# A change to a kernel

A Trainium2 kernel in raw Bass. Each change is traced through the code before it is run; then its result is given, and at the end why.

## The inputs

From the reference program:

~~~python
kernel_name = 'mk_prb_d2_jaxref_r8_2366e5'
~~~

The reference program's inputs, by name, type and shape:

~~~text
L0_attn_x: float32 [2, 1024, 128]
L0_attn_in_proj_w: float32 [512, 128]
L0_attn_A_log: float32 [256, 16]
L0_attn_B_mat: float32 [256, 16]
L0_attn_C_mat: float32 [256, 16]
L0_attn_out_proj_w: float32 [128, 256]
L0_attn_ln_w: float32 [128]
L0_attn_ln_b: float32 [128]
L0_ffn_gate_w: float32 [128, 8]
L0_ffn_sh_gate: float32 [128, 256]
L0_ffn_sh_up: float32 [128, 256]
L0_ffn_sh_down: float32 [256, 128]
L0_ffn_rt_gate: float32 [8, 128, 256]
L0_ffn_rt_up: float32 [8, 128, 256]
L0_ffn_rt_down: float32 [8, 256, 128]
L1_attn_Wq: float32 [128, 128]
L1_attn_bq: float32 [128]
L1_attn_Wk: float32 [128, 128]
L1_attn_bk: float32 [128]
L1_attn_Wv: float32 [128, 128]
L1_attn_bv: float32 [128]
L1_attn_Wp: float32 [128, 128]
L1_attn_bp: float32 [128]
L1_attn_bias_table: float32 [249, 16]
L1_attn_temperature: float32 [1]
L1_ffn_gate_w: float32 [64, 128]
L1_ffn_gate_bias: float32 [64]
L1_ffn_Wg: float32 [64, 88, 128]
L1_ffn_Wu: float32 [64, 88, 128]
L1_ffn_Wd: float32 [64, 128, 88]
L1_ffn_Sg: float32 [176, 128]
L1_ffn_Su: float32 [176, 128]
L1_ffn_Sd: float32 [128, 176]
~~~

## The kernel

This version passes the check below. Parts that the changes do not touch are left out, as marked.

~~~python
import concourse.bass as bass
from concourse import mybir
from contextlib import ExitStack
# ... lines 4 to 9 stand in the diff
X = mybir.AxisListType.X
P = 128
BATCH, LEN, DIM = 2, 1024, 128
TOK = BATCH * LEN
TILES = TOK // P
# ... lines 15 to 30 left out
HEADS, HD = 16, 8
QT = LEN // P
UNITS = HEADS * BATCH
PARTS_Q = (0, 0, 1, 1, 0, 2)
PARTS_K = (0, 1, 0, 1, 2, 0)
# ... lines 36 to 42 stand in the diff
FREE_TURNS = 3
TURN = 8
assert MT == 2 * TURN * (2 * TURNS - FREE_TURNS - 1)
SLOTS = MT + 8
KEY = 32768.0
def build(nc, A):
    ctx = ExitStack()
    with ctx:
        def sb(name, shape, dt=F32):
            return ctx.enter_context(nc.sbuf_tensor(name, shape, dt))
        def sem(name):
            return ctx.enter_context(nc.semaphore(name))
        ident = sb("ident", [P, P])
# ... lines 56 to 58 left out
        resid = sb("resid", [P, TILES, DIM])
        xnT = sb("xnT", [P, TOK])
        xsT = sb("xsT", [P, TOK])
# ... lines 62 to 84 left out
        w_gu = sb("w_gu", [P, 2 * I0])
# ... lines 86 to 90 left out
        stat = sb("stat", [P, 4, TILES])
# ... lines 92 to 106 left out
        def table():
# ... lines 108 to 115 left out
        parts = [carve(TOK // 2).bitcast(BF16) for _ in range(6)]
# ... lines 117 to 119 left out
        att = xnT[:, :].rearrange("p (t d) -> p t d", t=TILES)
# ... lines 121 to 124 left out
        inv, bqi, zero = small[:, 21:22], small[:, 22:23], small[:, 23:24]
# ... lines 126 to 129 left out
        slots = sb("slots", [P, TILES, TOPK], U32)
        w8 = sb("w8", [P, TILES, TOPK])
# ... lines 132 to 134 left out
        V = sb("V", [P, TILES, HEADS, HD + 1])
        nm = sb("nm", [P, UNITS, QT])
# ... lines 137 to 144 stand in the diff
        m_x, m_y = (act[:, k, :].rearrange("p (b a d) -> p b a d", b=2, a=2) for k in range(2))
        m_gu = sb("m_gu", [P, 2, 2, 2 * I1])
        m_dn = w_gu[:, :].rearrange("p (b a d) -> p b a d", b=2, a=2)
        m_xT = [w[:, :, :].rearrange("p a n -> p (a n)") for w in (w_dn, w_out)]
        m_th = zeros[:, :].rearrange("p (b n) -> p b n", b=2)
# ... lines 150 to 159 stand in the diff
        d_ys = nc.dram_tensor("d_ys", (MT * P, DIM), F32).ap()
        psum = ctx.enter_context(nc.psum_tensor("psum", [P, 8 * 512], F32))
        bank = [psum[:, i * 512:(i + 1) * 512] for i in range(8)]
# ... lines 163 to 189 left out
        mask_ready = sem("mask_ready"); rank_psum = sem("rank_psum"); slots_ready = sem("slots_ready")
        exp_ready = sem("exp_ready"); etab_psum = sem("etab_psum"); etab_ready = sem("etab_ready"); w8_ready = sem("w8_ready")
# ... lines 192 to 202 stand in the diff
        my_psum = sem("my_psum"); my_ready = sem("my_ready"); my_out = [sem(f"my_out{k}") for k in range(2)]
        y_in = [sem(f"y_in{k}") for k in range(2)]; y_used = sem("y_used"); fin_ready = sem("fin_ready"); attT_psum = sem("attT_psum"); attT_ready = sem("attT_ready")
# ... lines 205 to 209 left out
        def _(sp):
            for k in range(4):
                sp.dma_start(resid[:, 4 * k:4 * k + 4, :], A["x"][4 * k * P:4 * (k + 1) * P].rearrange("(t p) d -> p t d", p=P)).then_inc(s_x, 16)
            for dst, name in ((ident, "ident"), (iota8, "iota8"), (lnwb, "lnwb"), (w_gate0, "w_gate0")):
                sp.dma_start(dst[:, :], A[name]).then_inc(s_const, 16)
            sp.dma_start(ABC[:, :, :], A["abc"]).then_inc(s_const, 16)
            sp.dma_start(small[:, 0:21], A["small"]).then_inc(s_const, 16)
            sp.dma_start(w_in, A["w_in"]).then_inc(s_w, 16)
            sp.dma_start(w_out[:, :, :], A["w_out"]).then_inc(s_w, 16)
            sp.dma_start(w_gu[:, :], A["w_gu0"][0]).then_inc(wgu_in, 16)
            sp.dma_start(w_dn[:, :, :], A["w_dn0"][0]).then_inc(wdn_in, 16)
# ... lines 221 to 231 left out
            for dst, name in ((w_q, "w_q"), (w_k, "w_k"), (w_v, "w_v"), (bv_t, "bv_t"), (strict, "strict"), (ones, "ones"),
                              (w_gate1, "w_gate1"), (gbias, "gbias"), (w_sh, "w_sh")):
                sp.dma_start(dst, A[name]).then_inc(l1_w, 16)
            sp.dma_start(w_shd[0:I1, :, :], A["w_shd"]).then_inc(l1_w, 16)
            sp.dma_start(w_p[:, :], A["w_p"]).then_inc(l1_p, 16)
            sp.dma_start(bp_t, A["bp_t"]).then_inc(l1_p, 16)
            for k, (done, count) in {0: (part_ready, 1), 3: (part_ready, 2), 1: (part_ready, 3), 4: (part_ready, 4),
                                     2: (rest_step, 3), 5: (rest_step, 4)}.items():
                sp.wait_ge(done, count)
                sp.dma_start(d_parts[k], parts[k]).then_inc(parts_out, 16)
# ... lines 242 to 245 left out
            for side, (stack, groups) in enumerate(((Qs, PARTS_Q), (Ks, PARTS_K))):
                for g, part in enumerate(groups):
                    sp.dma_start(stack[8 * g:8 * g + 8, 0:UNITS * LEN].rearrange("d (h n) -> d h n", h=HEADS),
                                 d_parts[3 * side + part].rearrange("(h d) n -> d h n", d=HD)).then_inc(stacked, 16)
            sp.dma_start(Qs[MAXROW:64, 0:UNITS * LEN], A["fill_q"][0:16]).then_inc(stacked, 16)
# ... lines 251 to 266 stand in the diff
                sp.dma_start(m_x[:, buf, :, :], d_xs[bass.ds(j * PW, PW)].rearrange("(a p) d -> p a d", a=2)).then_inc(mx_in[buf], 16)
            def load_gu(experts, buf):
                for a in range(2):
                    sp.dma_start(m_gu[:, buf, a, :], A["w_gu1"][experts[a]].rearrange("a p n -> p (a n)")).then_inc(mgu_in[buf], 16)
            def load_dn(experts, buf):
                for a in range(2):
                    sp.dma_start(m_dn[0:I1, buf, a, :], A["w_dn1"][experts[a]].rearrange("a p n -> p (a n)")).then_inc(mdn_in[buf], 16)
            def experts(j):
                return [expert(2 * j + a) for a in range(2)]
            def pair_loads(it, i):
                j = TURN * it + i
                e_gu, e_dn = experts(j + 3), experts(j + 2)
                sp.wait_ge(mxT_psum, j + 3)
# ... lines 280 to 282 left out
                sp.wait_ge(my_psum, j + 1)
                load_dn(e_dn, i % 2)
                sp.wait_ge(my_ready, j + 2)
                sp.dma_start(d_ys[bass.ds(j * PW, PW)].rearrange("(a p) d -> p a d", a=2), m_y[:, i % 2, :, :]).then_inc(my_out[i % 2], 16)
# ... lines 287 to 290 left out
            sp.wait_ge(scattered, 16 * TILES * TOPK)
# ... lines 292 to 294 left out
            sp.wait_ge(mxT_psum, 1)
            load_x(2, 0)
            sp.wait_ge(mxT_psum, 2)
            load_x(3, 1)
            e2 = experts(2)
            sp.wait_ge(mgu_psum, 1)
# ... lines 301 to 308 stand in the diff
                sp.dma_start(d_nm[k].rearrange("c p n -> p c n"), nmT[k][:, :, :]).then_inc(nm_out, 16)
            sp.wait_ge(nm_out, 48)
# ... lines 311 to 318 stand in the diff
                sp.wait_ge(fin_ready, k + 1)
                sp.dma_start(A["out"][4 * k * P:4 * (k + 1) * P].rearrange("(t p) d -> p t d", p=P), resid[:, 4 * k:4 * k + 4, :]).then_inc(s_out, 16)
            sp.wait_ge(s_out, 64)
            for k in range(2):
                sp.wait_ge(mx_in[k], 16 * (MT // 4 + 2))
                sp.wait_ge(mgu_in[k], 32 * (MT // 4 + 2 - k))
                sp.wait_ge(mdn_in[k], 32 * (MT // 4 + 1))
        @block.gpsimd
        def _(pool):
# ... lines 328 to 373 left out
            pool.memset(V[:, :, :, HD:HD + 1], 1.0).then_inc(v_ones, 1)
            pool.memset(zero, 0.0).then_inc(v_ones, 1)
# ... lines 376 to 380 left out
            pool.tensor_tensor(resid[:, :, :], resid[:, :, :], bp_t.unsqueeze(1).broadcast_to([P, TILES, DIM]), ALU.add).then_inc(bp_added, 1)
            def rest(n, out, whole, part):
                pool.wait_ge(part_ready, n)
                pool.tensor_tensor(out, whole, part, ALU.subtract).then_inc(rest_step, 1)
            rest(1, qf, qf, parts[0])
            rest(2, kf, kf, parts[3])
            for c in range(CHUNKS):
                pool.wait_ge(sgu_evac, c + 1)
                if c:
                    pool.wait_ge(sdn_psum, c)
# ... lines 391 to 411 stand in the diff
            rows = [(t, k) for t in range(TILES) for k in range(TOPK)]
            def dispatch(count):
                for _ in range(min(count, len(rows))):
# ... lines 415 to 427 stand in the diff
                pool.tensor_tensor(m_h[0:I1, k2, :], m_th[0:I1, k2, :], m_u[0:I1, k2, :], ALU.mult).then_inc(ma_ready, 1)
# ... lines 429 to 452 stand in the diff
                sc.wait_ge(var_ready, k + 1)
                sc.activation(stat[:, 2, :], stat[:, 1, :], ACT.Sqrt).then_inc(std_ready, 1)
            for g in range(TILES // TB):
                sc.wait_ge(xnT_psum, g + 1)
                sc.activation(xnT[:, g * 512:(g + 1) * 512], bank[g % 2][:, :], ACT.Copy).then_inc(xnT_ready, 1)
            sc.wait_ge(logit_psum, 1)
            sc.activation(logit[:, :, :], bank[7][:, 0:TILES * E0], ACT.Copy).then_inc(logit_ready, 1)
# ... lines 460 to 530 left out
            sc.activation(parts[0], qf, ACT.Copy).then_inc(part_ready, 1)
            sc.activation(parts[3], kf, ACT.Copy).then_inc(part_ready, 1)
            for c in range(CHUNKS):
                if c:
                    sc.wait_ge(sact_ready, c)
                for m in range(2):
                    sc.wait_ge(sgu_psum, 2 * c + m + 1)
                    sc.activation(silu_g[0:I1, m, :], bank[m][0:I1, :], ACT.Silu)
                    last = sc.activation(up[0:I1, m, :], bank[2 + m][0:I1, :], ACT.Copy)
                last.then_inc(sgu_evac, 1)
            sc.wait_ge(rest_step, 1)
            sc.activation(parts[1], qf, ACT.Copy).then_inc(part_ready, 1)
            sc.wait_ge(rest_step, 2)
# ... lines 544 to 550 stand in the diff
                sc.activation(m_u[0:I1, k2, :], bank[6][0:I1, PW:2 * PW], ACT.Copy, scale=2.0).then_inc(mth_ready, 1)
            sc.wait_ge(stacked, 16 * 16)
# ... lines 553 to 555 left out
            with sc.Fori(0, TURNS - FREE_TURNS) as it:
                for i in range(TURN):
                    j = TURN * it + i
                    x_copy(j + 2, i % 2)
# ... lines 560 to 579 stand in the diff
            for g in range(TILES // TB):
                sc.wait_ge(attT_psum, g + 1)
                sc.activation(attT[:, g * 512:(g + 1) * 512], bank[g % 2], ACT.Copy).then_inc(attT_ready, 1)
        @block.tensor
        def _(pe):
# ... lines 585 to 634 left out
            def contract(w, i, d):
                step, scan = (f_step, scan_f) if d == 0 else (b_step, scan_b)
# ... lines 637 to 725 left out
            for c in range(2):
                last = pe.matmul(bank[0][0:1, c * P:(c + 1) * P], exp_of[:, c:c + 1], ident[:, :], start=True, stop=True)
# ... lines 728 to 730 left out
            pe.wait_ge(etab_ready, 1)
            pe.wait_ge(slots_ready, 1)
# ... lines 733 to 739 stand in the diff
                for m in range(2):
                    for a in range(2):
# ... lines 742 to 758 stand in the diff
                for k in range(4):
                    u = 4 * hp + k
                    for q in range(QT):
                        pair = bank[2 * (q % 2):2 * (q % 2) + 2]
                        pe.wait_ge(pair_free, 32 * hp + 8 * k + q + 1)
                        queries = Qs[0:KROWS, bass.ds(u * LEN + q * P, P)]
                        for a in range(2):
                            biased = a == 1 and q < 2
                            last = pe.matmul(pair[a], queries, Ks[0:KROWS, bass.ds(u * LEN + a * 512, 512)], start=True, stop=not biased)
# ... lines 768 to 785 stand in the diff
            for c in range(2):
                last = pe.transpose(bank[0][:, c * P:(c + 1) * P], nm[:, 16 * c:16 * c + 16, :].rearrange("p u q -> p (u q)"), ident[:, :])
            last.then_inc(nmT_psum, 1)
            def keys_scores(u, k, g):
                qh, kp = g // 4, g % 4
                for a in range(2):
                    kt = 2 * kp + a
                    out = bank[2 * (g % 2) + a]
                    biased = g == 3
# ... lines 795 to 804 stand in the diff
                    for g in range(8):
                        G = 32 * hp + 8 * k + g
                        pe.wait_ge(p_ready, G + 1)
                        if g == 1 and k % 2 == 0:
# ... lines 809 to 835 stand in the diff
            keys_scores(0, 0, 1)
            with pe.Fori(0, TURNS - 1) as hp:
                attend(hp, hp + TURNS - FREE_TURNS)
            attend(TURNS - 1, None)
            pe.wait_ge(att_ready, 4 * TURNS + 1)
# ... lines 841 to 848 left out
        def _(dve):
            steps = [0]
            def link(ins):
                steps[0] += 1
                ins.then_inc(ln_step, 1)
                dve.wait_ge(ln_step, steps[0])
# ... lines 855 to 960 left out
            flat = lambda a: a.rearrange("p t e -> p (t e)")
# ... lines 962 to 1039 left out
            dve.tensor_scalar(slots[:, :, :], etop[:, :, :], -1.0, KEY, ALU.mult, ALU.add).then_inc(slots_ready, 1)
# ... lines 1041 to 1043 left out
            dve.tensor_scalar(exp_of[:, :], exp_of[:, :], float(E1 - 1), None, ALU.min).then_inc(exp_ready, 1)
            for t in range(TILES):
                link(dve.tensor_tensor(cmp8, key[:, t, :].unsqueeze(1).broadcast_to([P, 8, E1]),
                                       etop[:, t, :].unsqueeze(2).broadcast_to([P, 8, E1]), ALU.is_equal))
                link(dve.tensor_tensor(cmp8b, cmp8, rw[:, t, :].unsqueeze(1).broadcast_to([P, 8, E1]), ALU.mult))
                link(dve.tensor_reduce(w8[:, t, :], cmp8b, X, ALU.add))
            dve.wait_ge(etab_psum, 1)
# ... lines 1051 to 1057 stand in the diff
                for k in range(4):
                    for q in range(QT):
                        n = 32 * hp + 8 * k + q
                        dve.wait_ge(sq_psum, n + 1)
                        dve.tensor_reduce(nm[:, bass.ds(4 * hp + k, 1), q:q + 1], psum[:, 1024 * (q % 2):1024 * (q % 2) + 1024].rearrange("p (a n) -> p a n", a=1),
# ... lines 1063 to 1120 stand in the diff
            for g in range(TILES // TB):
# ... lines 1122 to 1128 stand in the diff
    from concourse.bass_utils import run_bass_kernel_spmd
    import ml_dtypes
    def t(a):
        return np.ascontiguousarray(a)
    i = {k: np.asarray(v) for k, v in inputs.items()}
# ... lines 1134 to 1138 left out
    arrays = {
        "x": i["L0_attn_x"].reshape(TOK, DIM),
        "ident": np.eye(P, dtype=np.float32),
        "iota8": np.tile(np.arange(8, dtype=np.float32), (P, 1)),
        "lnwb": np.stack([i["L0_attn_ln_w"], i["L0_attn_ln_b"]], 1),
        "w_gate0": i["L0_ffn_gate_w"],
        "abc": np.stack([halves(i["L0_attn_A_log"]), halves(i["L0_attn_B_mat"]), halves(i["L0_attn_C_mat"])], 1),
        "w_in": i["L0_attn_in_proj_w"].T,
        "w_out": i["L0_attn_out_proj_w"].T.reshape(2, P, DIM).transpose(1, 0, 2),
        "w_gu0": np.stack(gu),
        "w_dn0": np.stack([d.reshape(2, P, DIM).transpose(1, 0, 2) for d in dn]),
# ... lines 1150 to 1161 stand in the diff
                                 np.tile(table[BIASED], (P, 1))], 1),
        "w_q": i["L1_attn_Wq"], "w_k": i["L1_attn_Wk"], "w_v": i["L1_attn_Wv"], "w_p": i["L1_attn_Wp"],
        "bv_t": np.tile(i["L1_attn_bv"], (P, 1)), "bp_t": np.tile(i["L1_attn_bp"], (P, 1)),
        "strict": np.triu(np.ones((P, P), np.float32), 1), "ones": np.ones((P, P), np.float32),
        "w_gate1": i["L1_ffn_gate_w"].T, "gbias": np.tile(i["L1_ffn_gate_bias"], (P, 1)),
        "w_sh": np.concatenate([i["L1_ffn_Sg"].T, i["L1_ffn_Su"].T], 1),
# ... lines 1168 to 1174 stand in the diff
    arrays = {k: t(v) for k, v in arrays.items()}
    nc = bacc.Bacc("TRN2", target_bir_lowering=False, num_devices=1)
    A = {k: nc.dram_tensor("in_" + k, v.shape, mybir.dt.from_np(v.dtype), kind="ExternalInput").ap() for k, v in arrays.items()}
    A["out"] = nc.dram_tensor("out", (TOK, DIM), F32, kind="ExternalOutput").ap()
    build(nc, A)
    r = run_bass_kernel_spmd(nc, [{"in_" + k: v for k, v in arrays.items()}], core_ids=[0])
    return r.results[0]["out"].reshape(BATCH, LEN, DIM)
~~~

## The check

Each version is built for the chip and then run in the instruction-level simulator with its race detector on. The run must end, and the outputs must be finite and agree with the reference within bounds. A version can fail by a data race, a semaphore race, a deadlock, NaN or inf, wrong values, a read of memory that it has not written, or a refusal by the build. The simulator fills memory that was never written with NaN and refuses most reads of bytes that still belong to an earlier tile.

## Change 1, to the kernel above

~~~diff
--- before.py
+++ after.py
@@ -4,6 +4,7 @@
 import numpy as np
 F32 = mybir.dt.float32
 BF16 = mybir.dt.bfloat16
+F16 = mybir.dt.float16
 U32 = mybir.dt.uint32
 ALU = mybir.AluOpType
 ACT = mybir.ActivationFunctionType
@@ -36,7 +37,9 @@
 KROWS = 65
 MAXROW = 8 * len(PARTS_Q)
 BIASED = 248
-CORNER = 2 * P
+CORNER = 3 * P
+STRIPS = ((0, 2 * P), (2 * P, P))
+P_SCALE = 8 * float(np.log(2.0))
 E1, I1, TOPK, GROUPS, TOPG = 64, 88, 8, 8, 4
 MT = TOK * TOPK // P + E1
 TURNS = HEADS // 2
@@ -137,8 +140,8 @@
         nmT = [sb(f"nmT{k}", [P, 2, P], BF16) for k in range(3)]
         nmr = xnT[:, 0:2 * P].rearrange("p (c n) -> p c n", c=2)
         rec = sb("rec", [P, QT, 4])
-        corner_f = sb("corner_f", [P, 2, 2 * CORNER + 1])
-        corner_p = sb("corner_p", [P, 2, 3, 2 * CORNER], BF16)
+        corner_f = sb("corner_f", [P, CORNER + 1])
+        corner_p = sb("corner_p", [P, 2, 3, CORNER], BF16)
         identb = sb("identb", [P, P], BF16)
         Pt = [silu_g, up]
         PW = 2 * P
@@ -150,10 +153,17 @@
         tail = arena[:, 2 * UNITS * U32W:34304]
         m_u = tail[:, 0:2 * PW].rearrange("p (b n) -> p b n", b=2)
         m_h = tail[:, 4 * PW:6 * PW].rearrange("p (b n) -> p b n", b=2)
-        ybuf = [tail[:, 0:TOPK * DIM].rearrange("p (k d) -> p k d", k=TOPK),
-                act[:, :, :].rearrange("p a n -> p (a n)").rearrange("p (k d) -> p k d", k=TOPK)]
+        ybuf = [[m_gu[:, :, :, :].rearrange("p b a n -> p (b a n)")[:, k * DIM:(k + 1) * DIM] for k in range(5)] +
+                [w_gu[:, k * DIM:(k + 1) * DIM] for k in range(3)],
+                [act[:, :, :].rearrange("p a n -> p (a n)")[:, k * DIM:(k + 1) * DIM] for k in range(8)]]
         OT = xsT[:, 0:LEN]
-        Vh = [xsT[:, LEN + 144 * k:LEN + 144 * (k + 1)].rearrange("p (t d) -> p t d", t=TILES) for k in range(2)]
+        VW = 3 * (HD + 1)
+        Vh = [xsT[:, LEN + 216 * k:LEN + 216 * (k + 1)].bitcast(BF16).rearrange("p (t d) -> p t d", t=TILES) for k in range(2)]
+        v_rest = nm[:, :, :].rearrange("p u q -> p (u q)")[:, 0:TILES * (HD + 1)].rearrange("p (t d) -> p t d", t=TILES)
+        v_sum = [sb(f"v_sum{k}", [P, 4, 4, HD + 1]) for k in range(2)]
+        p_hi_a = sb("p_hi_a", [P, 512])
+        p_hi = [a.bitcast(F16).rearrange("p (a n) -> p a n", a=2) for a in (p_hi_a[:, :], xsT[:, LEN + 512:2 * LEN])]
+        p_lo = [tail[:, 512 * k:512 * (k + 1)].bitcast(F16).rearrange("p (a n) -> p a n", a=2) for k in range(2)]
         d_parts = nc.dram_tensor("d_parts", (6, P, TOK), BF16).ap()
         d_nm = nc.dram_tensor("d_nm", (3, 2, P, P), BF16).ap()
         d_xs = nc.dram_tensor("d_xs", (SLOTS * P, DIM), F32).ap()
@@ -192,11 +202,12 @@
         scattered = sem("scattered"); bp_added = sem("bp_added")
         sgu_psum = sem("sgu_psum"); sgu_evac = sem("sgu_evac"); sact_ready = sem("sact_ready")
         sdn_psum = sem("sdn_psum"); sdn_added = sem("sdn_added")
-        corner_in = [sem(f"corner_in{k}") for k in range(2)]; corner_step = sem("corner_step")
+        corner_in = sem("corner_in"); corner_step = sem("corner_step")
         sq_psum = sem("sq_psum"); max_ready = sem("max_ready"); nmT_psum = sem("nmT_psum"); nmT_ready = sem("nmT_ready")
         nm_out = sem("nm_out"); nm_in = sem("nm_in")
-        st_psum = sem("st_psum"); p_ready = sem("p_ready"); p_free = sem("p_free"); pair_free = sem("pair_free"); att_ready = sem("att_ready")
-        acc_free = sem("acc_free"); v_head = sem("v_head"); OT_psum = sem("OT_psum")
+        st_psum = sem("st_psum"); p_ready = sem("p_ready"); pv_done = sem("pv_done"); hi0_ready = sem("hi0_ready"); hi1_ready = sem("hi1_ready")
+        lo0_ready = sem("lo0_ready"); lo1_ready = sem("lo1_ready"); v_step = sem("v_step"); OT_read = sem("OT_read"); pair_free = sem("pair_free"); att_ready = sem("att_ready")
+        acc_free = sem("acc_free"); OT_psum = sem("OT_psum")
         rec_ready = sem("rec_ready")
         mx_in, mgu_in, mdn_in = ([sem(f"{n}_in{k}") for k in range(2)] for n in ("mx", "mgu", "mdn")); mxT_psum = sem("mxT_psum"); mxT_ready = sem("mxT_ready"); mgu_psum = sem("mgu_psum"); mth_ready = sem("mth_ready")
         ma_step = sem("ma_step"); ma_ready = sem("ma_ready")
@@ -251,16 +262,17 @@
             sp.dma_start(Qs[64:65, 0:UNITS * LEN], A["fill_q"][15:16]).then_inc(stacked, 16)
             sp.dma_start(Ks[MAXROW:64, 0:UNITS * LEN], A["fill_k"][0:16]).then_inc(stacked, 16)
             sp.dma_start(Ks[64:65, 0:UNITS * LEN], A["fill_k"][15:16]).then_inc(stacked, 16)
-            def load_corner(n, buf):
-                sp.dma_start(corner_f[:, buf, :], A["corners"][bass.ds(n, 1)].rearrange("a p n -> p (a n)")).then_inc(corner_in[buf], 16)
-            for k in range(2):
-                load_corner(k, k)
-            def next_corner(n, buf):
-                sp.wait_ge(corner_step, 6 * (n + 1))
-                load_corner(n + 2, buf)
+            def load_corner(n):
+                sp.dma_start(corner_f[:, :], A["corners"][bass.ds(n, 1)].rearrange("a p n -> p (a n)")).then_inc(corner_in, 16)
+            def next_corner(n):
+                sp.wait_ge(corner_step, 6 * (n + 2))
+                load_corner(n + 2)
+            load_corner(0)
+            sp.wait_ge(corner_step, 6)
+            load_corner(1)
             with sp.Fori(0, FREE_TURNS) as hp:
                 for k in range(2):
-                    next_corner(2 * hp + k, k)
+                    next_corner(2 * hp + k)
             def expert(j):
                 return bass.ds(sp.value_load(etab[0:1, bass.ds(j, 1)], min_val=0, max_val=E1 - 1), 1)
             def load_x(j, buf):
@@ -301,8 +313,8 @@
             load_gu(e2, 0)
             with sp.Fori(0, TURNS - FREE_TURNS) as it:
                 for i in range(TURN):
-                    if i % 4 == 0:
-                        next_corner(2 * it + 2 * FREE_TURNS + i // 4, i // 4)
+                    if i % 4 == 3:
+                        next_corner(2 * it + 2 * FREE_TURNS + i // 4)
                     pair_loads(it, i)
             for k in range(3):
                 sp.wait_ge(nmT_ready, k + 1)
@@ -311,8 +323,8 @@
             sp.dma_start(Qs[MAXROW:MAXROW + 3, 0:UNITS * LEN], d_nm.rearrange("k c p n -> k (c p n)")).then_inc(nm_in, 16)
             with sp.Fori(TURNS - FREE_TURNS, MT // 2 // TURN) as it:
                 for i in range(TURN):
-                    if i % 4 == 0:
-                        next_corner(2 * it + 2 * FREE_TURNS + i // 4, i // 4)
+                    if i % 4 == 3:
+                        next_corner(2 * it + 2 * FREE_TURNS + i // 4)
                     pair_loads(it, i)
             for k in range(4):
                 sp.wait_ge(y_used, 4 * k + 4)
@@ -391,21 +403,24 @@
                 pool.tensor_tensor(act[0:I1, :, :], silu_g[0:I1, :, :], up[0:I1, :, :], ALU.mult).then_inc(sact_ready, 1)
             rest(3, parts[2], qf, parts[1])
             rest(4, parts[5], kf, parts[4])
-            def split_corner(n, buf, loads):
-                f, p = corner_f[:, buf, 0:2 * CORNER], corner_p[:, buf]
-                last_row = corner_f[:, buf, 2 * CORNER:].broadcast_to([P, 2 * CORNER])
-                pool.wait_ge(corner_in[buf], loads)
-                pool.tensor_tensor(f, f, last_row, ALU.subtract).then_inc(corner_step, 1)
-                pool.wait_ge(corner_step, 6 * n + 1)
-                pool.tensor_tensor(f, f, inv.broadcast_to([P, 2 * CORNER]), ALU.mult).then_inc(corner_step, 1)
-                pool.wait_ge(corner_step, 6 * n + 2)
-                pool.tensor_tensor(p[:, 0, :], f, zero.broadcast_to([P, 2 * CORNER]), ALU.add).then_inc(corner_step, 1)
-                pool.wait_ge(corner_step, 6 * n + 3)
-                pool.tensor_tensor(f, f, p[:, 0, :], ALU.subtract).then_inc(corner_step, 1)
-                pool.wait_ge(corner_step, 6 * n + 4)
-                pool.tensor_tensor(p[:, 1, :], f, zero.broadcast_to([P, 2 * CORNER]), ALU.add).then_inc(corner_step, 1)
-                pool.wait_ge(corner_step, 6 * n + 5)
-                pool.tensor_tensor(p[:, 2, :], f, p[:, 1, :], ALU.subtract).then_inc(corner_step, 1)
+            def split_step(n, buf, step):
+                f, p = corner_f[:, 0:CORNER], corner_p[:, buf]
+                def wide(a):
+                    return a.broadcast_to([P, CORNER])
+                if step == 0:
+                    pool.wait_ge(corner_in, 16 * (n + 1))
+                else:
+                    pool.wait_ge(corner_step, 6 * n + step)
+                out, a, b, op = [(f, f, wide(corner_f[:, CORNER:]), ALU.subtract),
+                                 (f, f, wide(inv), ALU.mult),
+                                 (p[:, 0, :], f, wide(zero), ALU.add),
+                                 (f, f, p[:, 0, :], ALU.subtract),
+                                 (p[:, 1, :], f, wide(zero), ALU.add),
+                                 (p[:, 2, :], f, p[:, 1, :], ALU.subtract)][step]
+                pool.tensor_tensor(out, a, b, op).then_inc(corner_step, 1)
+            def split_corner(n, buf):
+                for step in range(6):
+                    split_step(n, buf, step)
             pool.wait_ge(inv_ready, 1)
             pool.wait_ge(xs_zero, 16 * (SLOTS // 4))
             pool.wait_ge(slots_ready, 1)
@@ -415,13 +430,12 @@
                     t, k = rows.pop(0)
                     pool.indirect_dma_start(d_xs, bass.IndirectOffsetOnAxis(ap=slots[:, t, k:k + 1], axis=0),
                                             xn1[:, t, :], None).then_inc(scattered, 16)
-            split_corner(0, 0, 16)
-            split_corner(1, 1, 16)
+            split_corner(0, 0)
             dispatch(24)
             for n in range(2 * FREE_TURNS):
+                pool.wait_ge(sq_psum, 16 * n + 1)
+                split_corner(n + 1, (n + 1) % 2)
                 dispatch(21)
-                pool.wait_ge(sq_psum, 8 * (2 * n + 1) + 2)
-                split_corner(n + 2, n % 2, 16 * (n // 2 + 2))
             assert not rows
             def silu_mul(j, k2):
                 pool.wait_ge(mth_ready, j + 1)
@@ -429,24 +443,58 @@
             silu_mul(0, 0)
             with pool.Fori(0, TURNS - FREE_TURNS) as it:
                 for i in range(TURN):
-                    if i % 4 == 2:
+                    if i % 4 == 0:
                         n = 2 * it + 2 * FREE_TURNS + i // 4
-                        pool.wait_ge(sq_psum, 8 * (2 * n + 1) + 2)
-                        split_corner(n + 2, i // 4, 16 * (it + FREE_TURNS + 2))
+                        pool.wait_ge(sq_psum, 16 * n + 1)
+                        split_corner(n + 1, 1 - i // 4)
                     silu_mul(TURN * it + i + 1, (i + 1) % 2)
+            def head_v(n, buf):
+                v_n = V[:, :, bass.ds(n, 1), :].rearrange("p t a d -> p t (a d)")
+                parts = [Vh[buf][:, :, k * (HD + 1):(k + 1) * (HD + 1)] for k in range(3)]
+                nil = zero.unsqueeze(2).broadcast_to([P, TILES, HD + 1])
+                pool.tensor_tensor(parts[0], v_n, nil, ALU.add).then_inc(v_step, 1)
+                pool.tensor_tensor(v_rest, v_n, nil, ALU.add).then_inc(v_step, 1)
+                pool.wait_ge(v_step, 5 * n + 2)
+                pool.tensor_tensor(v_rest, v_rest, parts[0], ALU.subtract).then_inc(v_step, 1)
+                pool.wait_ge(v_step, 5 * n + 3)
+                pool.tensor_tensor(parts[1], v_rest, nil, ALU.add).then_inc(v_step, 1)
+                pool.wait_ge(v_step, 5 * n + 4)
+                pool.tensor_tensor(parts[2], v_rest, parts[1], ALU.subtract).then_inc(v_step, 1)
+            def low_parts(hp, final):
+                for k in range(4):
+                    for g in range(8):
+                        G = 32 * hp + 8 * k + g
+                        if g == 4 and k % 2 == 0:
+                            pool.wait_ge(pv_done, G - 2)
+                        pool.wait_ge(hi1_ready, G + 1)
+                        pool.tensor_tensor(p_lo[g % 2][:, 1, :], Pt[g % 2][:, 1, :], p_hi[g % 2][:, 1, :], ALU.subtract).then_inc(lo1_ready, 1)
+                        r = 8 * (k % 2) + g
+                        if r % 2 == 1 and r < 12 and not (final and k >= 2):
+                            split_step(HEADS + 2 * hp + 1 + k // 2, 1 - k // 2, r // 2)
+                        if final and (k % 2 == 1 or g % 2 == 0):
+                            gather()
+                        if r == 4 and k == 0:
+                            head_v(2 * hp + 1, 1)
+                        if r == 4 and k == 2 and not final:
+                            head_v(2 * hp + 2, 0)
+            pool.wait_ge(nmT_psum, 1)
+            head_v(0, 0)
             with pool.Fori(0, TURNS - 1) as hp:
-                for k in range(2):
-                    pool.wait_ge(st_psum, 8 * (4 * hp + 2 * k + 1) + 4)
-                    split_corner(HEADS + 2 * hp + k + 2, k, 16 * (HEADS // 2 + hp + 2))
+                low_parts(hp, False)
             for b in range(2):
                 pool.wait_ge(my_out[b], 16 * (MT // 4 + 1))
                 pool.wait_ge(mx_in[b], 16 * (MT // 4 + 2))
-            for t in range(TILES):
-                if t >= 2:
+                pool.wait_ge(mgu_in[b], 32 * (MT // 4 + 2 - b))
+                pool.wait_ge(mdn_in[b], 32 * (MT // 4 + 1))
+            returns = [(t, k) for t in range(TILES) for k in range(TOPK)]
+            def gather():
+                t, k = returns.pop(0)
+                if t >= 2 and k == 0:
                     pool.wait_ge(y_used, t - 1)
-                for k in range(TOPK):
-                    pool.indirect_dma_start(ybuf[t % 2][:, k, :], None, d_ys,
-                                            bass.IndirectOffsetOnAxis(ap=slots[:, t, k:k + 1], axis=0)).then_inc(y_in[t % 2], 16)
+                pool.indirect_dma_start(ybuf[t % 2][k], None, d_ys, bass.IndirectOffsetOnAxis(ap=slots[:, t, k:k + 1], axis=0)).then_inc(y_in[t % 2], 16)
+            low_parts(TURNS - 1, True)
+            while returns:
+                gather()
         @block.scalar
         def _(sc):
             for k in range(2):
@@ -544,7 +592,7 @@
             sc.activation(parts[4], kf, ACT.Copy).then_inc(part_ready, 1)
             def x_copy(j, k2):
                 sc.wait_ge(mxT_psum, j + 1)
-                sc.activation(m_xT[k2], bank[5][:, 0:PW], ACT.Copy).then_inc(mxT_ready, 1)
+                sc.activation(m_xT[k2], bank[7][:, 0:PW], ACT.Copy).then_inc(mxT_ready, 1)
             def silu_up(j, k2):
                 sc.wait_ge(mgu_psum, j + 1)
                 sc.activation(m_th[0:I1, k2, :], bank[6][0:I1, 0:PW], ACT.Silu)
@@ -560,20 +608,24 @@
                     silu_up(j + 1, (i + 1) % 2)
                     sc.wait_ge(my_psum, j + 1)
                     sc.wait_ge(my_out[i % 2], 16 * (TURN // 2 * it + i // 2 + 1))
-                    sc.activation(m_y[:, i % 2, :, :].rearrange("p a d -> p (a d)"), bank[7][:, 0:PW], ACT.Copy).then_inc(my_ready, 1)
-            sc.activation(stat[:, 0, :], stat[:, 1, :], ACT.Copy).then_inc(p_free, 2)
+                    sc.activation(m_y[:, i % 2, :, :].rearrange("p a d -> p (a d)"), bank[7][:, PW:2 * PW], ACT.Copy).then_inc(my_ready, 1)
+            sc.activation(stat[:, 0, :], stat[:, 1, :], ACT.Copy).then_inc(pv_done, 2)
             def exponentials(hp, experts_too):
                 for k in range(4):
                     for g in range(8):
                         G = 32 * hp + 8 * k + g
                         sc.wait_ge(st_psum, G + 1)
-                        sc.wait_ge(p_free, G + 1)
+                        sc.wait_ge(lo0_ready, G + 1)
+                        sc.wait_ge(lo1_ready, G + 1)
                         sc.activation(Pt[g % 2][:, :, :], psum[:, 1024 * (g % 2):1024 * (g % 2) + 1024].rearrange("p (a n) -> p a n", a=2),
                                       ACT.Exp).then_inc(p_ready, 1)
-                        if experts_too and g % 4 == 1:
+                        if experts_too and g % 4 == 3:
                             i = 2 * k + g // 4
                             sc.wait_ge(mgu_psum, TURN * (hp + TURNS - FREE_TURNS) + i + 2)
                             sc.activation(m_th[0:I1, (i + 1) % 2, :], bank[6][0:I1, 0:PW], ACT.Tanh, scale=0.5).then_inc(mth_ready, 1)
+                        sc.wait_ge(p_ready, G + 1)
+                        sc.wait_ge(pv_done, G + 1)
+                        sc.activation(p_hi[g % 2][:, 0, :], Pt[g % 2][:, 0, :], ACT.Copy).then_inc(hi0_ready, 1)
             with sc.Fori(0, TURNS - 1) as hp:
                 exponentials(hp, True)
             exponentials(TURNS - 1, False)
@@ -733,7 +785,7 @@
             def x_transpose(buf, loads):
                 pe.wait_ge(mx_in[buf], 16 * loads)
                 for a in range(2):
-                    last = pe.transpose(bank[5][:, a * P:(a + 1) * P], m_x[:, buf, a, :], ident[:, :])
+                    last = pe.transpose(bank[7][:, a * P:(a + 1) * P], m_x[:, buf, a, :], ident[:, :])
                 last.then_inc(mxT_psum, 1)
             def pair_gate_up(buf, loads):
                 pe.wait_ge(mgu_in[buf], 32 * loads)
@@ -742,17 +794,18 @@
                         last = pe.matmul(bank[6][0:I1, m * PW + a * P:m * PW + (a + 1) * P], m_gu[:, buf, a, m * I1:(m + 1) * I1],
                                          m_xT[buf][:, a * P:(a + 1) * P], start=True, stop=True)
                 last.then_inc(mgu_psum, 1)
-            def pair_turn(it, i):
-                j = TURN * it + i
-                half = TURN // 2 * it
-                pe.wait_ge(mxT_ready, j + 2)
-                x_transpose(i % 2, half + (i + 2) // 2 + 1)
-                pe.wait_ge(ma_ready, j + 1)
-                pair_gate_up((i + 1) % 2, half + (i + 1) // 2 + 1)
-                pe.wait_ge(mdn_in[i % 2], 32 * (half + i // 2 + 1))
-                pe.wait_ge(my_ready, j + 1)
+            def pair_x(it, i):
+                pe.wait_ge(my_ready, TURN * it + i + 1)
+                x_transpose(i % 2, TURN // 2 * it + (i + 2) // 2 + 1)
+            def pair_gu(it, i):
+                pe.wait_ge(mxT_ready, TURN * it + i + 2)
+                pe.wait_ge(ma_ready, TURN * it + i + 1)
+                pair_gate_up((i + 1) % 2, TURN // 2 * it + (i + 1) // 2 + 1)
+            def pair_down(it, i):
+                pe.wait_ge(mdn_in[i % 2], 32 * (TURN // 2 * it + i // 2 + 1))
+                pe.wait_ge(mxT_ready, TURN * it + i + 3)
                 for a in range(2):
-                    last = pe.matmul(bank[7][:, a * P:(a + 1) * P], m_h[0:I1, i % 2, a * P:(a + 1) * P], m_dn[0:I1, i % 2, a, :],
+                    last = pe.matmul(bank[7][:, PW + a * P:PW + (a + 1) * P], m_h[0:I1, i % 2, a * P:(a + 1) * P], m_dn[0:I1, i % 2, a, :],
                                      start=True, stop=True)
                 last.then_inc(my_psum, 1)
             def largest(hp, it):
@@ -768,18 +821,20 @@
                             if biased:
                                 if k % 2 == 0 and q == 0:
                                     pe.wait_ge(corner_step, 6 * (2 * hp + k // 2 + 1))
+                                off, w = STRIPS[q]
                                 for p in range(3):
-                                    last = pe.matmul(pair[1][:, CORNER:], identb[:, :], corner_p[:, k // 2, p, q * CORNER:(q + 1) * CORNER],
+                                    last = pe.matmul(pair[1][:, 512 - w:], identb[:, :], corner_p[:, k // 2, p, off:off + w],
                                                      start=False, stop=(p == 2))
                         last.then_inc(sq_psum, 1)
-                        if it is not None and q % 4 == 2:
-                            pair_turn(it, 2 * k + q // 4)
+                        if it is not None and q % 4 < 3:
+                            (pair_x, pair_gu, pair_down)[q % 4](it, 2 * k + q // 4)
             with pe.Fori(0, FREE_TURNS) as hp:
                 largest(hp, None)
             x_transpose(0, 1)
             pe.wait_ge(mxT_ready, 1)
             x_transpose(1, 1)
             pair_gate_up(0, 1)
+            pe.wait_ge(mxT_ready, 2)
             with pe.Fori(FREE_TURNS, TURNS) as hp:
                 largest(hp, hp - FREE_TURNS)
             pe.wait_ge(pair_free, 2 + 8 * UNITS)
@@ -795,10 +850,24 @@
                     last = pe.matmul(out, Ks[0:KROWS, bass.ds(u * LEN + kt * P, P)], Qs[0:KROWS, bass.ds(u * LEN + qh * 512, 512)],
                                      start=True, stop=not biased)
                     if biased:
+                        off, w = STRIPS[1 - a]
                         for p in range(3):
-                            last = pe.matmul(out[:, 0:CORNER], identb[:, :], corner_p[:, k // 2, p, a * CORNER:(a + 1) * CORNER],
+                            last = pe.matmul(out[:, 0:w], identb[:, :], corner_p[:, k // 2, p, off:off + w],
                                              start=False, stop=(p == 2))
                 last.then_inc(st_psum, 1)
+            def with_v(hp, k, g):
+                G = 32 * hp + 8 * k + g
+                for a in range(2):
+                    kt = 2 * (g % 4) + a
+                    pe.wait_ge((lo0_ready, lo1_ready)[a], G + 3)
+                    for half in (p_hi, p_lo):
+                        last = pe.matmul(bank[4 + g // 4][0:VW, :], Vh[k // 2][:, (k % 2) * QT + kt, :], half[g % 2][:, a, :],
+                                         start=(kt == 0 and half is p_hi), stop=(kt == QT - 1 and half is p_lo))
+                last.then_inc(pv_done, 1)
+            def products_back(out, qh):
+                for q in range(4):
+                    last = pe.transpose(out[:, q * P:(q + 1) * P], OT[:, (4 * qh + q) * P:(4 * qh + q + 1) * P], ident[:, :])
+                last.then_inc(OT_psum, 1)
             def attend(hp, it):
                 for k in range(4):
                     u = 4 * hp + k
@@ -809,27 +878,29 @@
                             pe.wait_ge(corner_step, 6 * (HEADS + 2 * hp + k // 2 + 1))
                         if it is not None or k < 3 or g < 6:
                             keys_scores(u if g < 6 else u + 1, k, (g + 2) % 8)
-                        if k == 0 and g == 0:
-                            pe.wait_ge(att_ready, 4 * hp + 1)
-                        if it is not None and g % 4 == 0:
-                            pair_turn(it, 2 * k + g // 4)
-                        if g == 0 and k % 2 == 0:
-                            pe.wait_ge(v_head, 2 * hp + k // 2 + 1)
-                        if g % 4 == 0:
+                        if g == 1 and k == 0:
+                            pe.wait_ge(OT_read, 2 * hp + 1)
+                        if it is not None and g % 4 == 1:
+                            pair_x(it, 2 * k + g // 4)
+                        if it is not None and g % 4 == 2:
+                            pair_gu(it, 2 * k + g // 4)
+                            pair_down(it, 2 * k + g // 4)
+                        if g == 1 and k % 2 == 0:
+                            pe.wait_ge(v_step, 5 * (2 * hp + k // 2 + 1))
+                        if g == 1 or g == 5:
                             pe.wait_ge(acc_free, 2 * u + g // 4 + 1)
-                        for a in range(2):
-                            kt = 2 * (g % 4) + a
-                            last = pe.matmul(bank[4][0:HD + 1, :], Vh[k // 2][:, (k % 2) * QT + kt, :], Pt[g % 2][:, a, :],
-                                             start=(kt == 0), stop=(kt == QT - 1))
-                        last.then_inc(p_free, 1)
+                        if g > 0:
+                            with_v(hp, k, g - 1)
+                        elif k > 0:
+                            with_v(hp, k - 1, 7)
+                if it is not None:
+                    pe.wait_ge(my_ready, TURN * it + TURN + 1)
+                    pe.wait_ge(ma_ready, TURN * it + TURN + 1)
                 pe.wait_ge(acc_free, 8 * hp + 9)
-                if it is not None:
-                    pe.wait_ge(mxT_ready, TURN * it + TURN + 2)
-                    pe.wait_ge(my_ready, TURN * it + TURN + 1)
-                for b in range(2):
-                    for q in range(4):
-                        last = pe.transpose(bank[5 + 2 * b][:, q * P:(q + 1) * P], OT[:, (4 * b + q) * P:(4 * b + q + 1) * P], ident[:, :])
-                    last.then_inc(OT_psum, 1)
+                products_back(bank[7], 0)
+                with_v(hp, 3, 7)
+                pe.wait_ge(acc_free, 8 * hp + 10)
+                products_back(bank[6], 1)
             pe.wait_ge(nm_in, 16)
             pe.wait_ge(nmT_ready, 3)
             keys_scores(0, 0, 0)
@@ -1051,7 +1122,10 @@
             dve.tensor_copy(etab[:, :], bank[0][0:1, 0:2 * P]).then_inc(etab_ready, 1)
             dve.memset(rec[:, :, 0:1], 0.0).then_inc(w8_ready, 1)
             dve.memset(rec[:, :, 1:2], 0.0).then_inc(my_ready, 1)
-            dve.memset(rec[:, :, 2:3], 0.0).then_inc(acc_free, 1)
+            dve.memset(rec[:, 4:6, 2:3], 0.0).then_inc(OT_read, 1)
+            dve.memset(rec[:, 0:2, 2:3], 0.0).then_inc(lo0_ready, 2)
+            dve.memset(rec[:, 2:4, 2:3], 0.0).then_inc(lo1_ready, 2)
+            dve.memset(rec[:, 6:8, 2:3], 0.0).then_inc(acc_free, 2)
             dve.memset(rec[:, :, 3:4], 0.0).then_inc(att_ready, 1)
             dve.memset(nmr, 0.0).then_inc(pair_free, 2)
             with dve.Fori(0, HEADS // 2) as hp:
@@ -1063,58 +1137,74 @@
                                           X, ALU.max, negate=True).then_inc(pair_free, 1)
             dve.wait_ge(nmT_psum, 1)
             nps = bank[0][:, 0:2 * P].rearrange("p (c n) -> p c n", c=2)
-            dve.tensor_copy(nmT[0][:, :, :], nps).then_inc(nmT_ready, 1)
+            link(dve.tensor_scalar(nmr, nps, P_SCALE, None, ALU.add))
+            dve.tensor_copy(nmT[0][:, :, :], nmr).then_inc(nmT_ready, 1)
             dve.wait_ge(nmT_ready, 1)
-            link(dve.tensor_tensor(nmr, nps, nmT[0][:, :, :], ALU.subtract))
+            link(dve.tensor_tensor(nmr, nmr, nmT[0][:, :, :], ALU.subtract))
             dve.tensor_copy(nmT[1][:, :, :], nmr).then_inc(nmT_ready, 1)
             dve.wait_ge(nmT_ready, 2)
             dve.tensor_tensor(nmT[2][:, :, :], nmr, nmT[1][:, :, :], ALU.subtract).then_inc(nmT_ready, 1)
-            def head_v(n, buf):
-                dve.tensor_copy(Vh[buf], V[:, :, bass.ds(n, 1), :].rearrange("p t a d -> p t (a d)")).then_inc(v_head, 1)
-            def pair_steps(it, i):
-                j = TURN * it + i
-                dve.wait_ge(mxT_psum, j + 3)
-                dve.tensor_copy(m_xT[i % 2], bank[5][:, 0:PW]).then_inc(mxT_ready, 1)
+            def pair_x(it, i):
+                dve.wait_ge(mxT_psum, TURN * it + i + 3)
+                dve.tensor_copy(m_xT[i % 2], bank[7][:, 0:PW]).then_inc(mxT_ready, 1)
+            def pair_h(hp, it, i):
                 k2 = (i + 1) % 2
-                dve.wait_ge(mth_ready, j + 2)
+                dve.wait_ge(mth_ready, TURN * it + i + 2)
                 dve.scalar_tensor_tensor(m_th[0:I1, k2, :], m_th[0:I1, k2, :], 1.0, bank[6][0:I1, 0:PW], ALU.add, ALU.mult).then_inc(ma_step, 1)
-                dve.wait_ge(ma_step, j - TURN * (TURNS - FREE_TURNS) + 1)
+                dve.wait_ge(ma_step, TURN * hp + i + 1)
                 dve.tensor_tensor(m_h[0:I1, k2, :], m_th[0:I1, k2, :], bank[6][0:I1, PW:2 * PW], ALU.mult).then_inc(ma_ready, 1)
-                dve.wait_ge(my_psum, j + 1)
+            def pair_y(it, i):
+                dve.wait_ge(my_psum, TURN * it + i + 1)
                 dve.wait_ge(my_out[i % 2], 16 * (TURN // 2 * it + i // 2 + 1))
-                dve.tensor_copy(m_y[:, i % 2, :, :].rearrange("p a d -> p (a d)"), bank[7][:, 0:PW]).then_inc(my_ready, 1)
+                dve.tensor_copy(m_y[:, i % 2, :, :].rearrange("p a d -> p (a d)"), bank[7][:, PW:2 * PW]).then_inc(my_ready, 1)
             def routed(t):
                 dve.wait_ge(y_in[t % 2], 16 * TOPK * (t // 2 + 1))
                 for k in range(TOPK):
-                    last = dve.scalar_tensor_tensor(resid[:, t, :], ybuf[t % 2][:, k, :], w8[:, t, k:k + 1], resid[:, t, :], ALU.mult, ALU.add)
+                    last = dve.scalar_tensor_tensor(resid[:, t, :], ybuf[t % 2][k], w8[:, t, k:k + 1], resid[:, t, :], ALU.mult, ALU.add)
                     if k < TOPK - 1:
                         link(last)
                 last.then_inc(y_used, 1)
+            def out_of_bank(hp, k, qh):
+                dve.wait_ge(pv_done, 32 * hp + 8 * k + 4 * qh + 6)
+                dve.tensor_copy(OT[32 * k:32 * k + VW, qh * 512:(qh + 1) * 512], bank[4 + qh][0:VW, :]).then_inc(acc_free, 1)
             def units(hp, it):
                 for k in range(4):
-                    for qh in range(2):
+                    for g in range(8):
+                        G = 32 * hp + 8 * k + g
+                        i = 2 * k + g // 4
+                        dve.wait_ge(p_ready, G + 1)
+                        dve.wait_ge(pv_done, G + 1)
+                        dve.tensor_copy(p_hi[g % 2][:, 1, :], Pt[g % 2][:, 1, :]).then_inc(hi1_ready, 1)
+                        dve.wait_ge(hi0_ready, G + 1)
+                        dve.tensor_tensor(p_lo[g % 2][:, 0, :], Pt[g % 2][:, 0, :], p_hi[g % 2][:, 0, :], ALU.subtract).then_inc(lo0_ready, 1)
+                        if g == 1 and k > 0:
+                            out_of_bank(hp, k - 1, 1)
+                        if g == 5:
+                            out_of_bank(hp, k, 0)
                         if it is not None:
-                            pair_steps(it, 2 * k + qh)
-                        dve.wait_ge(p_free, 32 * hp + 8 * k + 4 * qh + 6)
-                        dve.tensor_copy(OT[32 * k:32 * k + HD + 1, qh * 512:(qh + 1) * 512], bank[4][0:HD + 1, :]).then_inc(acc_free, 1)
-                        if it is None:
-                            routed(2 * k + qh)
-                    if k % 2 == 1 and it is not None:
-                        head_v(2 * hp + 2 + k // 2, k // 2)
-                for b in range(2):
-                    t_psum = bank[5 + 2 * b].rearrange("p (q k c) -> p q k c", q=4, k=4)
-                    dve.wait_ge(OT_psum, 2 * hp + b + 1)
-                    dve.reciprocal(rec[:, 4 * b:4 * b + 4, :].unsqueeze(3), t_psum[:, :, :, HD:HD + 1]).then_inc(rec_ready, 1)
-                    dve.wait_ge(rec_ready, 2 * hp + b + 1)
+                            if g % 4 == 1:
+                                pair_x(it, i)
+                            if g % 4 == 3:
+                                pair_y(it, i)
+                                pair_h(hp, it, i)
+                        elif g % 4 == 3 and i >= 2 and i < 7:
+                            routed(i - 2)
+                out_of_bank(hp, 3, 1)
+                dve.wait_ge(att_ready, 4 * hp + 1)
+                for qh in range(2):
+                    dve.wait_ge(OT_psum, 2 * hp + qh + 1)
+                    dve.tensor_reduce(v_sum[qh][:, :, :, :], bank[7 - qh].rearrange("p (q k c) -> p q k c", q=4, k=4)[:, :, :, 0:VW]
+                                      .rearrange("p q k (s d) -> p q k d s", s=3), X, ALU.add).then_inc(OT_read, 1)
+                    dve.wait_ge(OT_read, 2 * hp + qh + 2)
+                    dve.reciprocal(rec[:, 4 * qh:4 * qh + 4, :].unsqueeze(3), v_sum[qh][:, :, :, HD:HD + 1]).then_inc(rec_ready, 1)
+                    dve.wait_ge(rec_ready, 2 * hp + qh + 1)
                     for n in range(2):
-                        out = att[:, n * QT + 4 * b:n * QT + 4 * b + 4, bass.ds(2 * hp * HD, 2 * HD)].rearrange("p q (h d) -> p q h d", h=2)
-                        last = dve.tensor_tensor(out, bank[5 + 2 * b].rearrange("p (q h n c) -> p q h n c", q=4, h=2, n=2)[:, :, :, n, 0:HD],
-                                                 rec[:, 4 * b:4 * b + 4, :].rearrange("p q (h n) -> p q h n", h=2)[:, :, :, n:n + 1].broadcast_to([P, 4, 2, HD]),
-                                                 ALU.mult)
-                        last.then_inc(att_ready, 1)
+                        out = att[:, n * QT + 4 * qh:n * QT + 4 * qh + 4, bass.ds(2 * hp * HD, 2 * HD)].rearrange("p q (h d) -> p q h d", h=2)
+                        dve.tensor_tensor(out, v_sum[qh][:, :, :, 0:HD].rearrange("p q (h n) d -> p q h n d", h=2)[:, :, :, n, :],
+                                          rec[:, 4 * qh:4 * qh + 4, :].rearrange("p q (h n) -> p q h n", h=2)[:, :, :, n:n + 1].broadcast_to([P, 4, 2, HD]),
+                                          ALU.mult).then_inc(att_ready, 1)
             dve.wait_ge(scattered, 16 * TILES * TOPK)
-            for k in range(2):
-                head_v(k, k)
+            dve.wait_ge(ma_ready, TURN * (TURNS - FREE_TURNS) + 1)
             with dve.Fori(0, TURNS - 1) as hp:
                 units(hp, hp + TURNS - FREE_TURNS)
             units(TURNS - 1, None)
@@ -1122,7 +1212,7 @@
                 dve.wait_ge(fin_psum, g + 1)
                 dve.tensor_tensor(resid[:, g * TB:(g + 1) * TB, :], resid[:, g * TB:(g + 1) * TB, :], bank[2 + g].rearrange("p (t d) -> p t d", t=TB), ALU.add).then_inc(fin_ready, 1)
             dve.wait_ge(fin_ready, TILES // TB)
-            for t in range(QT, TILES):
+            for t in range(5, TILES):
                 routed(t)
 def kernel(**inputs):
     import concourse.bacc as bacc
@@ -1150,12 +1240,11 @@
     }
     table = i["L1_attn_bias_table"]
     rows = np.arange(P)
-    q_major = np.clip(rows[:, None, None] + P * np.arange(2)[None, :, None] - (np.arange(CORNER) + LEN - CORNER)[None, None, :] + LEN - 1, 0, BIASED)
-    k_major = np.clip(np.arange(CORNER)[None, None, :] - (rows[:, None, None] + P * np.arange(2)[None, :, None] + LEN - CORNER) + LEN - 1, 0, BIASED)
-    def corners(index):
-        flat = np.concatenate([index.reshape(P, 2 * CORNER), np.full((P, 1), BIASED)], 1)
-        return table.T[:, flat]
-    ck = corners(k_major)
+    near = np.arange(2 * P)
+    q_major = np.clip(rows[:, None, None] + P * np.arange(2)[None, :, None] - (near + LEN - 2 * P)[None, None, :] + LEN - 1, 0, BIASED)
+    k_major = np.clip(near[None, None, :] - (rows[:, None, None] + P * np.arange(2)[None, :, None] + LEN - 2 * P) + LEN - 1, 0, BIASED)
+    def corners(strips):
+        return table.T[:, np.concatenate(strips + [np.full((P, 1), BIASED)], 1)]
     arrays.update({
         "small": np.concatenate([i["L1_attn_bq"][:, None], i["L1_attn_bk"][:, None], np.tile(i["L1_attn_temperature"], (P, 1)),
                                  rows[:, None].astype(np.float32), rows[:, None].astype(np.float32) + P,
@@ -1168,7 +1257,7 @@
         "w_shd": i["L1_ffn_Sd"].T.reshape(2, I1, DIM).transpose(1, 0, 2),
         "w_gu1": np.concatenate([i["L1_ffn_Wg"].transpose(0, 2, 1), i["L1_ffn_Wu"].transpose(0, 2, 1)], 2),
         "w_dn1": i["L1_ffn_Wd"].transpose(0, 2, 1),
-        "corners": np.concatenate([corners(q_major), ck]),
+        "corners": np.concatenate([corners([q_major[:, 0], q_major[:, 1, P:]]), corners([k_major[:, 1], k_major[:, 0, 0:P]])]),
         "fill_q": np.zeros((16, UNITS * LEN), ml_dtypes.bfloat16),
         "fill_k": np.concatenate([np.ones((3, UNITS * LEN)), np.zeros((13, UNITS * LEN))]).astype(ml_dtypes.bfloat16),
     })
~~~

### Trace

1. Hunks in order.
   - F16, STRIPS, `CORNER = 384` and P_SCALE are added.
   - `corner_f` becomes single-buffered.
   - `ybuf` moves to m_gu/w_gu and act, as lists of eight slices.
   - Vh becomes three bf16 parts of V. p_hi and p_lo are fp16, placed in p_hi_a, xsT and tail.
   - Semaphores `pv_done`, `hi0/hi1_ready`, `lo0/lo1_ready`, `v_step` and `OT_read` replace p_free and v_head.
   - SP: the corner load order changes.
   - Pool: `split_step`, `head_v`, `low_parts` and `gather` are new, and gathers are spread through the last turn.
   - Scalar: x_copy reads bank 7, m_y comes from bank 7's upper half, and hi0 is produced.
   - PE: x and down share bank 7, and `with_v` writes banks 4/5.
   - DVE: hi1, lo0, out_of_bank and v_sum are new, and `routed` is called inside the last turn.
   - Host: the corner arrays are narrower.

2. Sizes. MT = 2048*8/128 + 64 = 192, so there are 96 pairs. 12 turns of 8 pairs cover them, as 5 + 7. Vh[k] holds 216 fp32 = 432 bf16 = 16*27, so VW = 27 fits. The two Vh buffers end at LEN+432, and p_hi[1] starts at LEN+512. m_gu has 704 columns per partition, and five slices use 640.

3. Corner chain. Could the single `corner_f` be overwritten while it is being split? `next_corner(n)` waits `corner_step` 6*(n+2), which is the end of split n+1, then loads n+2. The split waits corner_in 16*(n+1). The second SP loop ends at it = 11, i = 7: n = 29, loading 31, and the host supplies 32 corners. In low_parts, splits run at r = 1,3,..,11, six steps. In the last turn only k < 2 splits, giving corner 31. Counts agree. For the reader of buffer 1 (k = 2,3 of the prior turn), the pool's `hi1_ready` wait implies that those scores were consumed.

4. Product pipeline, first trips. pv_done, lo0_ready and lo1_ready start at 2. At G = 0, scalar passes lo waits of 1, writes Pt[0] and increments p_ready. DVE and scalar pass `pv_done` 1 and write p_hi[0]. DVE then makes lo0 after hi0 and pool makes lo1 after hi1. At G = 2, Pt[0] needs lo0/lo1 >= 3, so G = 0's low parts are done. p_hi[0] needs pv_done 3, the product of G = 0. The PE issues with_v(G-1), whose waits of G' + 3 match the initial 2. p_lo[0] at G = 2 is covered by the same pv_done on DVE, and for pool through `hi1_ready`. No cycle appears.

5. head_v. Vh[1] is rewritten at k = 0, g = 4 after `pv_done` >= 32hp+2, so every product of the prior turn is finished. Vh[0] at k = 2, g = 4 waits 32hp+18, which covers sixteen products of this turn. The PE waits v_step 5*(n+1). v_rest lies in nm, and pool waits nmT_psum first.

6. Bank 7 in two halves. Do x transpose and down collide with readers? pair_x waits my_ready j+1, so the previous m_y copy is complete. pair_down waits mxT_ready j+3, so the x copy of j+2 is complete. DVE reads each half only after mxT_psum or my_psum. The closing transposes wait my_ready and ma_ready for the turn, and the next turn's bank writes wait `OT_read`: g == 1 waits 2hp+1 before pair_x, covering both reduces of the prior turn. This holds.

7. p_lo shares tail with m_u. DVE waits `ma_ready` 41 before units, after silu_mul(40), the last pool read of m_u. Closed.

8. ybuf over m_gu, w_gu and act. Pool waits my_out, mx_in, mgu_in and mdn_in at their final counts. The last loads are themselves issued after the PE's last reads of each buffer (gu 98 after mgu_psum for 96). Memory is free at the first gather.

9. Do the gathers arrive as fast as `routed` asks for them? Pool in the last turn issues one gather when `final and (k % 2 == 1 or g % 2 == 0)`.
   - k = 0: g = 0,2,4,6, four gathers.
   - k = 1: eight gathers, total 12.
   - k = 2: four, total 16.
   - k = 3: eight, total 24.

   Each tile needs TOPK = 8 of them: `dve.wait_ge(y_in[t % 2], 16 * TOPK * (t // 2 + 1))`.

10. DVE in the last turn runs `elif g % 4 == 3 and i >= 2 and i < 7: routed(i - 2)` with i = 2k + g//4. At k = 1, g = 3, i = 2: routed(0) needs y_in[0] >= 128, eight gathers of tile 0. Pool has issued 4 + 4 by its own k = 1, g = 3. That step's gather depends only on hi1_ready for this G, which DVE has already incremented. The wait is met.

11. At k = 1, g = 7, i = 3: routed(1) needs y_in[1] >= 128, so gathers 9 to 16. By the end of k = 1 pool has issued 12, so y_in[1] reaches only 64. The next gather is at k = 2, g = 0, behind `pool.wait_ge(hi1_ready, G + 1)` with G = 32*7+16 = 240, i.e. 241. `hi1_ready` stands at 240. Its next increment is DVE's tensor_copy at k = 2, g = 0, which follows routed(1) in DVE program order. DVE waits for pool and pool waits for DVE.

12. Can another increment break the cycle? y_in is incremented in the shown code only by `gather`. hi1_ready is incremented only by the DVE copy. The tail `while returns: gather()` comes after low_parts. The supply also falls short overall: routed(4) at k = 3, g = 3 would need 40 gathers, and all of low_parts issues 24. The stall does not depend on timing.

13. Remaining places. P_SCALE multiplies exp by 256, below fp16's range, and cancels in the reciprocal. The V and P operands are bf16 and fp16, and the Trainium skill does not say whether that mix is refused. v_sum reads one PSUM input in DVE, and its output is in SBUF. Some init lines for the OT gap rows are left out.

14. Weighing. The circular wait in the last turn is certain on every schedule: y_in[1] at 64 of 128 against hi1_ready at 240 of 241. The possible earlier failure is the bf16 × fp16 matmul at build, which nothing printed shows to be illegal. The forecast is a hang in turn 7, unit k = 1, g = 7.

Verdict before the run: it deadlocks (chance of passing: 4 in 100).

### Result

The version deadlocked.

~~~text
DeadlockException: Deadlock detected!
simulate(): machine quiescent with 49 timeline(s) still parked — deadlock:
  core 0 I-1804: parked on SemWait { wait: SyncWait { sync_type: semaphore, id: 217, ant_name: Some("y_used"), wait_mode: sem_ge_imm, wait_value: Some(4), wait_reg: None }, receive_overhead_ns: 0 }
  core 0 I-3187: parked on SemWait { wait: SyncWait { sync_type: semaphore, id: 189, ant_name: Some("hi1_ready"), wait_mode: sem_ge_imm, wait_value: Some(241), wait_reg: None }, receive_overhead_ns: 35 }
  core 0 I-4642: parked on SemWait { wait: SyncWait { sync_type: semaphore, id: 190, ant_name: Some("lo0_ready"), wait_mode: sem_ge_imm, wait_value: Some(243), wait_reg: None }, receive_overhead_ns: 4 }
  core 0 I-7537: parked on SemWait { wait: SyncWait { sync_type: semaphore, id: 190, ant_name: Some("lo0_ready"), wait_mode: sem_ge_imm, wait_value: Some(243), wait_reg: None }, receive_overhead_ns: 29 }
[cut]
~~~

## Trying a fix

Steps 9 to 12 found this: hi1_ready parked at 241 is the pool's k = 2, g = 0 wait behind routed(1), with twelve gathers issued. y_used at 4 follows. Two gathers per step from step 4 supply all five in-turn tiles; cutting routed calls would lose that overlap.

~~~diff
--- before.py
+++ after.py
@@ -472,5 +472,6 @@
                         if r % 2 == 1 and r < 12 and not (final and k >= 2):
                             split_step(HEADS + 2 * hp + 1 + k // 2, 1 - k // 2, r // 2)
-                        if final and (k % 2 == 1 or g % 2 == 0):
+                        if final and 8 * k + g >= 4:
+                            gather()
                             gather()
                         if r == 4 and k == 0:
~~~

Tile t is gathered in steps 4t + 4 to 4t + 7 and routed(t) runs at step 4t + 11, so each y_in wait is supplied. Tile t's y_used wait needs routed(t - 2) at step 4t + 3, one step earlier, so it closes no cycle. Low parts issue 56 gathers; the tail issues 72. The unrun closing transposes, possible aliases in left-out lines and final accuracy remain the risks. Chance of passing: 84 in 100.

The patched version passed the check.

The run confirms that the pace of the gathers was the fault; the patched version was not run on a chip. The patch cures it and keeps all five in-turn `routed` calls, at the price of more gather issues between Pool's low parts. "routed(t) runs at step 4t + 11" holds for tiles 0 to 4: `i < 7` leaves later tiles to the closing loop. Fewer in-turn calls, with the remaining tiles moved to the closing loop, would be another mend.

## Why change 1 failed

The rule comes from the code: a wait must be fed by work that needs nothing later from the waiter. Before the change, Pool's gathers stood in a loop of their own, with no wait on the exponentials' chain between them. From the third tile on they waited only for `y_used`, that is for tiles already routed. A chip would hang too: the instruction orders and semaphore counts are the program's own, and the Trainium skill's page Debugging Trainium Hangs names unsatisfiable waits as a cause.

The trace in hindsight. The forecast was right, and for the real cause. Step 11 decided it, and its counts hold.

Step 10 is false in "depends only on hi1_ready for this G": at k = 1, g = 3 the gather also follows `split_step`, which waits `corner_step` 6*31 + 5 = 191, met by Pool's own earlier steps, so the conclusion stands.

Step 8's "after mgu_psum for 96" rests on left-out lines in `pair_loads`.

Step 12's shortfall is a second symptom of the same schedule; the patched version has issued 48 gathers by k = 3, g = 3, where 40 are needed. Step 13's doubt about a bf16 with fp16 matmul is settled for the build and simulator, since the patched version keeps it; on a chip it is not run.

To carry over. When a producer's DMA issues are interleaved with a loop paced by its consumer, tabulate cumulative issues against cumulative demand at each consumer wait, and check that no issue which that wait still needs depends on anything the consumer does after it.
